# A change to a kernel

A Trainium2 kernel in raw Bass. Each change is traced through the code before it is run; then its result is given, and at the end why.

## The inputs

From the reference program:

~~~python
kernel_name = 'mk_flamingo_gated_d1_seqx_r8_243b42'
~~~

The reference program's inputs, by name, type and shape:

~~~text
x: float32 [8, 128, 512]
ctx_4096: float32 [8, 128, 512]
g_xattn: float32 [1]
g_ffn: float32 [1]
L0_xattn_Wq: float32 [512, 512]
L0_xattn_bq: float32 [512]
L0_xattn_Wk: float32 [512, 128]
L0_xattn_bk: float32 [128]
L0_xattn_Wv: float32 [512, 128]
L0_xattn_bv: float32 [128]
L0_xattn_Wo: float32 [512, 512]
L0_xattn_bo: float32 [512]
L0_ffn_w1: float32 [1792, 512]
L0_ffn_w1_scale: float32 [14, 4]
L0_ffn_w3: float32 [1792, 512]
L0_ffn_w3_scale: float32 [14, 4]
L0_ffn_w2: float32 [512, 1792]
L0_ffn_w2_scale: float32 [4, 14]
~~~

## The kernel

This version passes the check below. Parts that the changes do not touch are left out, as marked.

~~~python
from contextlib import ExitStack
import concourse.bass as bass
from concourse import mybir
F32 = mybir.dt.float32
F32R = mybir.dt.float32r
F16 = mybir.dt.float16
BF16 = mybir.dt.bfloat16
ALU = mybir.AluOpType
ACT = mybir.ActivationFunctionType
AX = mybir.AxisListType
P = 128
NBATCH = 8
DM = 512
KB = DM // P
HEADS = 32
KVH = 8
GJ = HEADS // KVH
DH = DM // HEADS
KVD = KVH * DH
PAIRS = KVH // 2
ROWS = 96
VC = 3 * DH + 1
FF = 1792
NCH = FF // P
HALVES = 2
HT = NBATCH // HALVES
TOK = HT * P
W13 = 2 * KB * P
CW = W13 + DM
NSC = CW // P
CHUNKS = HALVES * NCH
NRAW = 3
NEARLY = 5
NE, NL = 4, 4
EPS = 1e-5
SCALE = DH ** -0.5
KV0, Q0, O0 = 0, KB * 2 * KVD, KB * 2 * KVD + KB * DM
PW = O0 + KB * DM
QH = Q0 + KB * DM // 2
BQ, BK, BO = 0, DM, DM + 2 * KVD
BIAS = BO + DM
GATE, SC = BIAS, BIAS + 2
SMALL = SC + NCH * NSC
def build(nc, x, ctxt, wproj, small, wff, out):
    with ExitStack() as ctx:
        def sb(name, shape, dt=F32):
            return ctx.enter_context(nc.sbuf_tensor(name, shape, dt))
        def sem(name):
            return ctx.enter_context(nc.semaphore(name))
        def need(eng, s, n):
            if isinstance(n, int) and n <= 0:
                return
            eng.wait_ge(s, n)
        def r32(ap):
            return ap.bitcast(F32)
        X = sb("X", [P, NBATCH, DM])
# ... lines 57 to 59 left out
        tg = sb("tg", [P, 2])
        w13H = sb("w13H", [P, 2, W13], F32R)
        w13L = sb("w13L", [P, 2, W13], F32R)
        ps = ctx.enter_context(nc.psum_tensor("ps", [P, 8, 512], F32))
        W0, W1, W2, PVB = (ps[:, 4 + i, :] for i in range(4))
        G = (ps[:, 2, :], W0)
        U = (ps[:, 3, :], W2)
        Y = (ps[:, 0, :], ps[:, 1, :], PVB, W1)
        att = ctx.enter_context(ExitStack())
        def sa(name, shape, dt=F32):
            return att.enter_context(nc.sbuf_tensor(name, shape, dt))
        raw = sa("raw", [P, PW])
        WpH = sa("WpH", [P, PW], F32R)
        WpL = sa("WpL", [P, PW], F32R)
        PH = sa("PH", [P, KVH, GJ * P], F16)
        PL = sa("PL", [P, NL, GJ * P], F16)
        Vp = sa("Vp", [P, NBATCH, KVH, VC + 1], BF16)
        on = sa("on", [P, HEADS, DH])
# ... lines 78 to 90 left out
        xn = sa("xn", [P, DM])
        aTL = sa("aTL", [P, DM], F32R)
        x2n = sa("x2n", [P, DM])
        E = sa("E", [P, NE, GJ * P])
# ... lines 95 to 98 left out
        brow = sa("brow", [P, BIAS], F32R)
        st1, mv1, ve1, rs1 = sa("st1", [P, 6]), sa("mv1", [P, 2]), sa("ve1", [P, 1]), sa("rs1", [P, 1])
        st2, mv2, ve2, rs2 = sa("st2", [P, 6]), sa("mv2", [P, 2]), sa("ve2", [P, 1]), sa("rs2", [P, 1])
        mx = sa("mx", [P, PAIRS, GJ, 2])
        Mtok = sa("Mtok", [P, PAIRS, GJ, 2, 2], F32R)
        vres = sa("vres", [P, KVH, DH])
        rden = sa("rden", [P, HEADS])
        att.close()
        wres = sb("wres", [P, NCH, CW])
        w2H = sb("w2H", [P, 2, DM], F32R)
        w2L = sb("w2L", [P, 2, DM], F32R)
        T = sb("T", [P, 2, TOK])
        A = sb("A", [P, 2, TOK])
# ... lines 112 to 123 left out
        stats1, mean1, ve1_ok, rs1_ok, xn_ok = (sem(n) for n in ("stats1", "mean1", "ve1_ok", "rs1_ok", "xn_ok"))
        stats2, mean2, ve2_ok, rs2_ok, x2n_ok = (sem(n) for n in ("stats2", "mean2", "ve2_ok", "rs2_ok", "x2n_ok"))
# ... lines 126 to 129 left out
        v1_ok, r1_ok, v2_ok, v3_ok = sem("v1_ok"), sem("r1_ok"), sem("v2_ok"), sem("v3_ok")
        kst_ps, kst_ok, qst_ps, qst_ok = sem("kst_ps"), sem("kst_ok"), sem("qst_ps"), sem("qst_ok")
        s_ps, max_ok, mH_ok, mL_ok = sem("s_ps"), sem("max_ok"), sem("mH_ok"), sem("mL_ok")
        mT_ps, mrows = sem("mT_ps"), sem("mrows")
        st_ps, exp_ok, pL_ok = sem("st_ps"), sem("exp_ok"), sem("pL_ok")
        pv_ps, pv_read, on_ok = sem("pv_ps"), sem("pv_read"), sem("on_ok")
        aT_ps, aTH_ok, aTL_ok = sem("aT_ps"), sem("aTH_ok"), sem("aTL_ok")
        o_ps, x2_ok, xcopy_ok = sem("o_ps"), sem("x2_ok"), sem("xcopy_ok")
        x2T_ps, x2H_ok, x2L_ok = sem("x2T_ps"), sem("x2H_ok"), sem("x2L_ok")
        scaled = sem("scaled")
        w13H_ok, w13L_ok, w2H_ok, w2L_ok = sem("w13H_ok"), sem("w13L_ok"), sem("w2H_ok"), sem("w2L_ok")
        g_ps, u_ps, t_ok, a_ok, h_ok, hH_ok, hL_ok = (sem(n) for n in ("g_ps", "u_ps", "t_ok", "a_ok", "h_ok", "hH_ok", "hL_ok"))
        y_used = sem("y_used")
        y_ps, fin_ok, out_done = sem("y_ps"), sem("fin_ok"), sem("out_done")
        block = ctx.enter_context(nc.Block())
        def last(i):
            return isinstance(i, int) and i == NBATCH - 1
        def attention(eng, step):
            for i in (-1, 0):
                step(i, i + 2, i + 1, i if i > -1 else None, None)
            with eng.Fori(1, NBATCH - 2) as i:
                step(i, i + 2, i + 1, i, i - 1)
            for i in (NBATCH - 2, NBATCH - 1):
                step(i, None, i + 1 if i < NBATCH - 1 else None, i, i - 1)
        def feed_forward(eng, ffn):
            for h in range(HALVES):
                c0 = h * NCH
                if h:
                    ffn(h, c0, 0, 0, 1)
                ffn(h, c0 + 1, 1, 1, 2 if h else None)
                with eng.Fori(1, NCH // 2 - 1) as p:
                    ffn(h, c0 + 2 * p, 2 * p, 0, 2 * p + 1)
                    ffn(h, c0 + 2 * p + 1, 2 * p + 1, 1, 2 * p + 2)
                ffn(h, c0 + NCH - 2, NCH - 2, 0, NCH - 1)
                ffn(h, c0 + NCH - 1, NCH - 1, 1, 0 if h < HALVES - 1 else None)
        @block.sync
        def _(sp):
            sp.dma_start(xn[:], x[0]).then_inc(x_in, 16)
            sp.dma_start(raw[:, KV0:Q0], wproj[:, KV0:Q0]).then_inc(wkv_in, 16)
            sp.dma_start(raw[:, Q0:QH], wproj[:, Q0:QH]).then_inc(wq_in, 16)
            sp.dma_start(raw[:, QH:O0], wproj[:, QH:O0]).then_inc(wq2_in, 16)
            sp.dma_start(browf[0:33, :], small[:, 0:BIAS].broadcast_to([33, BIAS])).then_inc(bias_in, 16)
            sp.wait_ge(xT_ps, 1)
            sp.dma_start(xn[:], x[1]).then_inc(x_in, 16)
            sp.dma_start(raw[:, O0:PW], wproj[:, O0:PW]).then_inc(wo_in, 16)
            sp.wait_ge(ctL_ok, 1)
            sp.dma_start(ct[:], ctxt[1]).then_inc(ct_in, 16)
            sp.dma_start(gsc[:], small[:, GATE:SMALL].broadcast_to([P, SMALL - GATE])).then_inc(gsc_in, 16)
            sp.dma_start(X[:], x.rearrange("b p n -> p b n")).then_inc(xres_in, 16)
            with sp.Fori(2, NBATCH) as b:
                sp.wait_ge(ctL_ok, b)
                sp.dma_start(ct[:], ctxt[b]).then_inc(ct_in, 16)
                sp.wait_ge(xT_ps, b)
                sp.dma_start(xn[:], x[b]).then_inc(x_in, 16)
            sp.wait_ge(wpL_ok, 3)
            sp.wait_ge(woL_ok, 1)
# ... lines 186 to 200 left out
        def _(pool):
# ... lines 202 to 217 left out
            pool.memset(unit[:], 1.0).then_inc(consts, 1)
            pool.memset(Vp[:, :, :, 3 * DH:VC], 1.0).then_inc(consts, 1)
            pool.wait_ge(consts, 11)
            pool.wait_ge(ve1_ok, 1)
            pool.tensor_tensor(rs1[:], ve1[:], neghalf[:], ALU.pow).then_inc(rs1_ok, 1)
            pool.wait_ge(ctH_ok, 1)
            pool.tensor_tensor(ctL[:], ct[:], r32(ctH[:]), ALU.subtract).then_inc(ctL_ok, 1)
            def scale(c):
                w = wres[:, c, :].rearrange("p (a n) -> p a n", n=P)
                v = gsc[:, 2 + c * NSC:2 + (c + 1) * NSC].unsqueeze(2).broadcast_to([P, NSC, P])
                pool.wait_ge(wff_in[c], 16)
                pool.tensor_tensor(w, w, v, ALU.mult).then_inc(scaled, 1)
            def step(i, a, f, b, l):
                def low(g):
                    pool.wait_ge(exp_ok, 2 * (8 * b + g + 1))
                    need(pool, pv_ps, 8 * b + g - NL + 1)
                    pool.tensor_tensor(PL[:, g % NL, :], E[:, g % NE, :], PH[:, g, :], ALU.subtract).then_inc(pL_ok, 1)
                if a is not None:
                    pool.wait_ge(ct_in, 16 * (a + 1))
                    need(pool, kv_ps, a)
                    pool.tensor_tensor(ctH[:], ct[:], unit[:].broadcast_to([P, DM]), ALU.mult).then_inc(ctH_ok, 1)
                if isinstance(i, int) and i >= NBATCH - 2:
                    if i == NBATCH - 2:
                        pool.wait_ge(gsc_in, 16)
                    scale(i - NBATCH + 2)
                if b is not None:
                    low(0)
                    low(1)
                if a is not None:
                    need(pool, xn_ok, a)
                    pool.wait_ge(ve1_ok, a + 1)
                    pool.tensor_tensor(rs1[:], ve1[:], neghalf[:], ALU.pow).then_inc(rs1_ok, 1)
                if b is not None:
                    low(2)
                    low(3)
                    low(4)
                if l is not None:
                    need(pool, x2n_ok, l)
                    pool.wait_ge(ve2_ok, l + 1)
                    pool.tensor_tensor(rs2[:], ve2[:], neghalf[:], ALU.pow).then_inc(rs2_ok, 1)
                if b is not None:
                    low(5)
                if a is not None:
                    pool.wait_ge(ctH_ok, a + 1)
                    pool.tensor_tensor(ctL[:], ct[:], r32(ctH[:]), ALU.subtract).then_inc(ctL_ok, 1)
                if isinstance(i, int) and i == -1:
                    pool.wait_ge(wpH_ok, 4)
                    pool.tensor_tensor(WpL[:, O0:PW], raw[:, O0:PW], r32(WpH[:, O0:PW]), ALU.subtract).then_inc(woL_ok, 1)
                if b is not None:
                    low(6)
                    low(7)
            attention(pool, step)
            scale(2)
            pool.wait_ge(ve2_ok, NBATCH)
            pool.wait_ge(x2n_ok, NBATCH - 1)
            pool.tensor_tensor(rs2[:], ve2[:], neghalf[:], ALU.pow).then_inc(rs2_ok, 1)
            for c in range(3, NCH):
                scale(c)
        @block.scalar
        def _(act):
            act.dma_start(ct[:], ctxt[0]).then_inc(ct_in, 16)
            def weights_high(s, c0, c1):
                act.wait_ge(s, 16)
                act.activation(WpH[:, c0:c1], raw[:, c0:c1], ACT.Copy).then_inc(wpH_ok, 1)
            def x_high(a):
                act.wait_ge(xT_ps, a + 1)
                need(act, q_ps, a)
                act.activation(xTH[:], W1, ACT.Copy).then_inc(xTH_ok, 1)
            def k_high(a):
                act.wait_ge(kv_ps, a + 1)
                need(act, ktokL, 2 * a)
                for gg in range(2):
                    act.activation(Ktok[:, :, gg, 0:2, gg, :],
                                   W0[:, 0:KVD].rearrange("p (a g d) -> p a g d", a=PAIRS, g=2)[:, :, gg, :]
                                   .unsqueeze(2).broadcast_to([P, PAIRS, 2, DH]), ACT.Copy).then_inc(ktokH, 1)
            def q_high(a):
                act.wait_ge(q_ps, a + 1)
                need(act, qst_ps, 4 * a)
                need(act, qtokL, a)
                act.activation(Qtok[:, :, 0:3:2, :], W2.rearrange("p (a d) -> p a d", d=32)
                               .unsqueeze(2).broadcast_to([P, PAIRS * GJ, 2, 32]), ACT.Copy).then_inc(qtokH, 1)
            def o_high(l):
                act.wait_ge(aT_ps, l + 1)
                need(act, o_ps, l)
                act.activation(aTH[:], W1, ACT.Copy).then_inc(aTH_ok, 1)
            def x2_high(l):
                act.wait_ge(x2T_ps, l + 1)
                act.activation(x2H[:, :, bass.ds(l * P, P)], W1.rearrange("p (k n) -> p k n", k=KB),
                               ACT.Copy).then_inc(x2H_ok, 1)
            def split13(c, n, s):
                act.wait_ge(scaled, n + 1)
                need(act, u_ps, c - 1)
                act.activation(w13H[:, s, :], wres[:, n, 0:W13], ACT.Copy).then_inc(w13H_ok, 1)
# ... lines 311 to 319 left out
            q_high(0)
            def step(i, a, f, b, l):
                def exps(g):
                    act.wait_ge(st_ps, 8 * b + g + 1)
                    need(act, pL_ok, 8 * b + g - NE + 1)
                    act.activation(E[:, g % NE, :], ps[:, g % 2, :], ACT.Exp, scale=SCALE).then_inc(exp_ok, 1)
                    need(act, pv_ps, 8 * b + g - KVH + 1)
                    act.activation(PH[:, g, :], ps[:, g % 2, :], ACT.Exp, scale=SCALE).then_inc(exp_ok, 1)
                def stack_k(h):
                    act.wait_ge(kst_ps, 4 * f + h + 1)
                    act.activation(Kst[0:ROWS, h, :, :], W0[0:ROWS, 0:2 * P].rearrange("p (g k) -> p g k", g=2),
                                   ACT.Copy).then_inc(kst_ok, 1)
                def stack_q(h):
                    act.wait_ge(qst_ps, 4 * f + h + 1)
                    act.activation(Qst[0:ROWS, h, :], W1[0:ROWS, :], ACT.Copy).then_inc(qst_ok, 1)
                def max_rows(n, h):
                    act.wait_ge(mT_ps, 4 * n + h + 1)
                    act.activation(Qst[ROWS:ROWS + 4, h, :], (W1 if h == 1 else W0)[0:4, :], ACT.Copy).then_inc(mrows, 1)
                if b is not None:
                    max_rows(b, 1)
# ... lines 340 to 384 left out
                if isinstance(i, int) and i == -1:
                    act.wait_ge(gsc_in, 16)
                    act.activation(tg[:], gsc[:, 0:2], ACT.Tanh).then_inc(tanhg, 1)
                if a is not None:
                    k_high(a)
            attention(act, step)
            def tanh(c, s):
                act.wait_ge(g_ps, c + 1)
                need(act, a_ok, c - 1)
                act.activation(T[:, s, :], G[s], ACT.Tanh, scale=0.5).then_inc(t_ok, 1)
            def w2_high(h, c, n, s):
                need(act, y_used, c - 1 - h)
                act.activation(w2H[:, s, :], wres[:, n, W13:CW], ACT.Copy).then_inc(w2H_ok, 1)
            def h_high(c, s):
                act.wait_ge(h_ok, c + 1)
                act.activation(hH[:, s, :], hf[:, s, :], ACT.Copy).then_inc(hH_ok, 1)
            def ffn(h, c, n, s, ahead):
                if ahead is not None:
                    split13(c + 1, ahead, 1 - s)
                tanh(c, s)
                w2_high(h, c, n, s)
                h_high(c, s)
# ... lines 407 to 418 left out
        def _(dve):
            dve.memset(r32(Ktok[:]), 0.0).then_inc(zeros, 1)
            dve.memset(r32(Qst[ROWS:P, 0:2, :]), 0.0).then_inc(zeros, 1)
            def weights_low(n, c0, c1):
                dve.wait_ge(wpH_ok, n)
                dve.tensor_tensor(WpL[:, c0:c1], raw[:, c0:c1], r32(WpH[:, c0:c1]), ALU.subtract).then_inc(wpL_ok, 1)
            def stats(a):
                dve.wait_ge(x_in, 16 * (a + 1))
                dve.bn_stats(st1[:], xn[:]).then_inc(stats1, 1)
                dve.wait_ge(stats1, a + 1)
            def variance(a):
                dve.bn_aggr(mv1[:], st1[:]).then_inc(mean1, 1)
            def epsilon(a):
                dve.wait_ge(mean1, a + 1)
                dve.tensor_scalar(ve1[:], mv1[:, 1:2], EPS, None, ALU.add).then_inc(ve1_ok, 1)
            def normalise(a):
                dve.wait_ge(rs1_ok, a + 1)
                dve.tensor_scalar(xn[:], xn[:], mv1[:, 0:1], rs1[:, 0:1], ALU.subtract, ALU.mult).then_inc(xn_ok, 1)
            def x_low(a):
                dve.wait_ge(xTH_ok, a + 1)
                dve.tensor_tensor(xTL[:], W1, r32(xTH[:]), ALU.subtract).then_inc(xTL_ok, 1)
            def k_low(a):
                dve.wait_ge(ktokH, 2 * a + 2)
                for gg in range(2):
                    dve.tensor_tensor(Ktok[:, :, gg, 2, gg, :],
                                      W0[:, 0:KVD].rearrange("p (a g d) -> p a g d", a=PAIRS, g=2)[:, :, gg, :],
                                      r32(Ktok[:, :, gg, 0, gg, :]), ALU.subtract).then_inc(ktokL, 1)
            def v_first(a):
                dve.tensor_copy(Vp[:, a, :, 0:DH], W0[:, KVD:2 * KVD].rearrange("p (g d) -> p g d", g=KVH)).then_inc(v1_ok, 1)
            def v_rest(a):
                dve.wait_ge(v1_ok, a + 1)
                dve.tensor_tensor(vres[:], W0[:, KVD:2 * KVD].rearrange("p (g d) -> p g d", g=KVH), Vp[:, a, :, 0:DH],
                                  ALU.subtract).then_inc(r1_ok, 1)
            def q_low(a):
                dve.wait_ge(qtokH, a + 1)
                dve.tensor_tensor(Qtok[:, :, 1, :], W2.rearrange("p (a d) -> p a d", d=32),
                                  r32(Qtok[:, :, 0, :]), ALU.subtract).then_inc(qtokL, 1)
            def pv_reduce(b, q):
                dve.wait_ge(pv_ps, 8 * b + 2 * q + 2)
                if q == 0:
                    need(dve, aT_ps, b)
                v = PVB[:, 0:8 * VC].rearrange("p (h c) -> p h c", c=VC)
                dve.tensor_reduce(on[:, 8 * q:8 * q + 8, :], v[:, :, 0:3 * DH].rearrange("p h (t d) -> p h d t", t=3),
                                  AX.X, ALU.add).then_inc(pv_read, 1)
                dve.reciprocal(rden[:, 8 * q:8 * q + 8], v[:, :, 3 * DH]).then_inc(pv_read, 1)
            def pv_norm(b, q):
                o = on[:, 8 * q:8 * q + 8, :]
                dve.wait_ge(pv_read, 2 * (4 * b + q) + 2)
                dve.tensor_tensor(o, o, rden[:, 8 * q:8 * q + 8].unsqueeze(2).broadcast_to([P, 8, DH]),
                                  ALU.mult).then_inc(on_ok, 1)
            def max_reduce(f, h):
                dve.wait_ge(s_ps, 4 * f + h + 1)
                dve.tensor_reduce(mx[:, h, :, :], ps[:, 2:4, :].rearrange("p b (j g k) -> p (b j) g k", j=2, g=2),
                                  AX.X, ALU.max).then_inc(max_ok, 1)
            def max_high(f, h):
                dve.wait_ge(max_ok, 4 * f + h + 1)
                need(dve, mT_ps, 4 * (f - 1) + h + 1)
                dve.tensor_scalar(Mtok[:, h, :, :, 0], mx[:, h, :, :], -1.0, None, ALU.mult).then_inc(mH_ok, 1)
            def max_low(f, h):
                dve.wait_ge(mH_ok, 4 * f + h + 1)
                dve.scalar_tensor_tensor(out=Mtok[:, h, :, :, 1], in0=mx[:, h, :, :], scalar=-1.0,
                                         in1=r32(Mtok[:, h, :, :, 0]), op0=ALU.mult, op1=ALU.subtract).then_inc(mL_ok, 1)
            def attention_low(l):
                dve.wait_ge(aTH_ok, l + 1)
                dve.tensor_tensor(aTL[:], W1, r32(aTH[:]), ALU.subtract).then_inc(aTL_ok, 1)
            def residual(l):
                dve.wait_ge(o_ps, l + 1)
                if isinstance(l, int) and l == 0:
                    dve.wait_ge(xres_in, 16)
                    dve.wait_ge(tanhg, 1)
                need(dve, x2T_ps, l)
                dve.scalar_tensor_tensor(out=x2n[:], in0=W2, scalar=tg[:, 0:1], in1=X[:, l, :],
                                         op0=ALU.mult, op1=ALU.add).then_inc(x2_ok, 1)
            def statistics2(l):
                dve.wait_ge(x2_ok, l + 1)
                dve.bn_stats(st2[:], x2n[:]).then_inc(stats2, 1)
                dve.wait_ge(stats2, l + 1)
            def keep_x2(l):
                dve.tensor_copy(X[:, l, :], x2n[:]).then_inc(xcopy_ok, 1)
            def variance2(l):
                dve.bn_aggr(mv2[:], st2[:]).then_inc(mean2, 1)
            def epsilon2(l):
                dve.wait_ge(mean2, l + 1)
                dve.tensor_scalar(ve2[:], mv2[:, 1:2], EPS, None, ALU.add).then_inc(ve2_ok, 1)
            def normalise2(l):
                dve.wait_ge(rs2_ok, l + 1)
                dve.wait_ge(xcopy_ok, l + 1)
                dve.tensor_scalar(x2n[:], x2n[:], mv2[:, 0:1], rs2[:, 0:1], ALU.subtract, ALU.mult).then_inc(x2n_ok, 1)
            def x2_low(l):
                dve.wait_ge(x2H_ok, l + 1)
                dve.tensor_tensor(x2L[:, :, bass.ds(l * P, P)], W1.rearrange("p (k n) -> p k n", k=KB),
                                  r32(x2H[:, :, bass.ds(l * P, P)]), ALU.subtract).then_inc(x2L_ok, 1)
            def split13(c, n, s):
                dve.wait_ge(w13H_ok, c + 1)
                dve.tensor_tensor(w13L[:, s, :], wres[:, n, 0:W13], r32(w13H[:, s, :]), ALU.subtract).then_inc(w13L_ok, 1)
            dve.wait_ge(consts, 8)
            dve.tensor_copy(identr[:], ident[:]).then_inc(selrows, 1)
            dve.tensor_copy(ones[:], one2[:]).then_inc(selrows, 1)
            stats(0)
            variance(0)
            epsilon(0)
            dve.memset(r32(Qst[ROWS:P, 2:4, :]), 0.0).then_inc(zeros, 1)
            normalise(0)
            weights_low(1, KV0, Q0)
            weights_low(2, Q0, QH)
            x_low(0)
            weights_low(3, QH, O0)
            dve.wait_ge(browH_ok, 1)
            dve.tensor_tensor(brow[32:33, :], browf[32:33, :], r32(brow[32:33, :]), ALU.subtract).then_inc(brow_ok, 1)
            k_low(0)
            v_first(0)
            v_rest(0)
            dve.wait_ge(consts, 11)
            dve.tensor_copy(Kst[ROWS:P, :, :, :], sel[ROWS:P, :, :].unsqueeze(1)
                            .broadcast_to([P - ROWS, PAIRS, 2, P])).then_inc(selrows, 1)
            q_low(0)
            def step(i, a, f, b, l):
# ... lines 536 to 539 left out
                    max_reduce(b, 3)
                if a is not None:
                    stats(a)
                if l is not None:
                    attention_low(l)
                if f is not None:
                    dve.wait_ge(r1_ok, f + 1)
                    dve.tensor_copy(Vp[:, f, :, DH:2 * DH], vres[:]).then_inc(v2_ok, 1)
                if b is not None:
                    max_high(b, 3)
                if a is not None:
                    variance(a)
                    epsilon(a)
                if b is not None:
                    max_low(b, 3)
                if isinstance(i, int) and i == NBATCH - 2:
                    split13(0, 0, 0)
                if a is not None:
                    normalise(a)
                if f is not None:
                    max_reduce(f, 0)
                if b is not None:
                    pv_reduce(b, 0)
                if a is not None:
                    x_low(a)
                if f is not None:
                    dve.wait_ge(v2_ok, f + 1)
                    dve.tensor_tensor(Vp[:, f, :, 2 * DH:3 * DH], vres[:], Vp[:, f, :, DH:2 * DH], ALU.subtract).then_inc(v3_ok, 1)
                if l is not None:
                    residual(l)
                    statistics2(l)
# ... lines 571 to 575 left out
                    max_low(f, 0)
                if l is not None:
                    epsilon2(l)
                    keep_x2(l)
                if b is not None:
                    pv_reduce(b, 1)
                if l is not None:
                    normalise2(l)
                if f is not None:
                    max_reduce(f, 1)
                    max_high(f, 1)
                if b is not None:
                    pv_norm(b, 0)
                if l is not None:
                    x2_low(l)
                if f is not None:
                    max_low(f, 1)
                if b is not None:
                    pv_norm(b, 1)
                    pv_reduce(b, 2)
                if f is not None:
                    max_reduce(f, 2)
                if b is not None:
                    pv_norm(b, 2)
                if a is not None:
                    q_low(a)
                    k_low(a)
                if f is not None:
                    max_high(f, 2)
                if a is not None:
                    v_first(a)
                if f is not None:
                    max_low(f, 2)
                if a is not None:
                    v_rest(a)
            attention(dve, step)
            def final(h):
                for t in range(HT):
                    n = h * HT + t
                    dve.wait_ge(y_ps, n + 1)
                    dve.scalar_tensor_tensor(out=X[:, n, :], in0=Y[t], scalar=tg[:, 1:2], in1=X[:, n, :],
                                             op0=ALU.mult, op1=ALU.add).then_inc(fin_ok, 1)
            def silu(c, s):
                dve.wait_ge(t_ok, c + 1)
                need(dve, h_ok, c - 1)
                dve.scalar_tensor_tensor(out=A[:, s, :], in0=T[:, s, :], scalar=1.0, in1=G[s],
                                         op0=ALU.add, op1=ALU.mult).then_inc(a_ok, 1)
            def gated(c, s):
                dve.wait_ge(u_ps, c + 1)
                dve.wait_ge(a_ok, c + 1)
                need(dve, hL_ok, c - 1)
                dve.scalar_tensor_tensor(out=hf[:, s, :], in0=A[:, s, :], scalar=0.5, in1=U[s],
                                         op0=ALU.mult, op1=ALU.mult).then_inc(h_ok, 1)
            def w2_low(c, n, s):
                dve.wait_ge(w2H_ok, c + 1)
                dve.tensor_tensor(w2L[:, s, :], wres[:, n, W13:CW], r32(w2H[:, s, :]), ALU.subtract).then_inc(w2L_ok, 1)
            def h_low(c, s):
                dve.wait_ge(hH_ok, c + 1)
                dve.tensor_tensor(hL[:, s, :], hf[:, s, :], r32(hH[:, s, :]), ALU.subtract).then_inc(hL_ok, 1)
            def ffn(h, c, n, s, ahead):
                if ahead is not None:
                    split13(c + 1, ahead, 1 - s)
                if isinstance(c, int) and c == NCH:
                    final(0)
                silu(c, s)
                gated(c, s)
                w2_low(c, n, s)
                h_low(c, s)
# ... lines 644 to 650 left out
            w2_low(0, 0, 0)
            residual(l)
            statistics2(l)
            keep_x2(l)
            variance2(l)
            epsilon2(l)
            h_low(0, 0)
            normalise2(l)
            split13(2, 2, 0)
            x2_low(l)
            feed_forward(dve, ffn)
            final(1)
        @block.tensor
        def _(pe):
            def three(out_ap, aH, aL, bH, bL, start, stop):
                pe.matmul(out_ap, aH, bH, start=start, stop=False)
                pe.matmul(out_ap, aH, bL, start=False, stop=False)
                return pe.matmul(out_ap, aL, bH, start=False, stop=stop)
            def turn(out_ap, in_ap):
                if in_ap.dtype == F32R:
                    return pe.matmul(out_ap.bitcast(F32R), in_ap, identr[:], start=True, stop=True, is_transpose=True)
                return pe.matmul(out_ap, in_ap, ident[:], start=True, stop=True, is_transpose=True)
            def turn4(bank, src):
                for k in range(KB):
                    m = turn(bank[:, k * P:(k + 1) * P], src[:, k * P:(k + 1) * P])
                return m
            def project(bank, width, H, L, w0, blocks):
                for k in blocks:
                    c = slice(w0 + k * width, w0 + (k + 1) * width)
                    three(bank[:, 0:width], H[:, k * P:(k + 1) * P], L[:, k * P:(k + 1) * P],
                          WpH[:, c], WpL[:, c], k == 0, False)
            def add_bias(bank, width, b0):
                return pe.matmul(bank[:, 0:width], ones[0:33, :], brow[0:33, b0:b0 + width], start=False, stop=True)
            def g_or_u(c, s, h, which, blocks=range(KB)):
                m0, bank, done = ((0, G[s], g_ps), (KB, U[s], u_ps))[which]
                for k in blocks:
                    w = slice((m0 + k) * P, (m0 + k + 1) * P)
                    t = slice(h * TOK, (h + 1) * TOK)
                    m = three(bank, w13H[:, s, w], w13L[:, s, w], x2H[:, k, t], x2L[:, k, t], k == 0, k == KB - 1)
                if k == KB - 1:
                    m.then_inc(done, 1)
            def values(b, g):
                pe.wait_ge(pL_ok, 8 * b + g + 1)
                if g % 2 == 0:
                    need(pe, pv_read, 2 * (4 * b + g // 2))
                for j in range(GJ):
                    h = (g % 2) * GJ + j
                    o = PVB[:, h * VC:(h + 1) * VC]
                    v = Vp[:, b, g, 0:VC]
                    pe.matmul(o, PH[:, g, j * P:(j + 1) * P], v, start=True, stop=False)
                    m = pe.matmul(o, PL[:, g % NL, j * P:(j + 1) * P], v, start=False, stop=True)
                m.then_inc(pv_ps, 1)
            pe.wait_ge(consts, 11)
            pe.wait_ge(xn_ok, 1)
            turn4(W1, xn).then_inc(xT_ps, 1)
            pe.wait_ge(ctL_ok, 1)
            pe.wait_ge(wpL_ok, 1)
# ... lines 708 to 712 left out
            pe.wait_ge(brow_ok, 1)
            add_bias(W0, 2 * KVD, BK).then_inc(kv_ps, 1)
            pe.wait_ge(wpL_ok, 3)
            project(W2, DM, xTH, xTL, Q0, range(2, KB))
            add_bias(W2, DM, BQ).then_inc(q_ps, 1)
            pe.wait_ge(zeros, 3)
            def step(i, a, f, b, l):
                def scores_t(g):
                    pe.wait_ge(mrows, 4 * b + g // 2 + 1)
                    need(pe, exp_ok, 2 * (8 * b + g - 1))
                    pe.matmul(ps[:, g % 2, :], Kst[:, g // 2, g % 2, :], Qst[:, g // 2, :],
                              start=True, stop=True).then_inc(st_ps, 1)
                def stack_k(h):
                    for gg in range(2):
                        m = turn(W0[0:ROWS, gg * P:(gg + 1) * P],
                                 Ktok[:, h, gg, :, :, :].rearrange("p t g d -> p (t g d)"))
                    m.then_inc(kst_ps, 1)
                def stack_q(h):
                    for j in range(GJ):
                        m = turn(W1[0:ROWS, j * P:(j + 1) * P],
                                 Qtok[:, h * GJ + j, :, :].rearrange("p t d -> p (t d)"))
                    m.then_inc(qst_ps, 1)
                def scores(f, h):
                    pe.wait_ge(kst_ok, 4 * f + h + 1)
                    pe.wait_ge(qst_ok, 4 * f + h + 1)
                    need(pe, max_ok, 4 * f + h)
                    for j in range(GJ):
                        m = pe.matmul(ps[:, 2 + j // 2, (j % 2) * 2 * P:(j % 2 + 1) * 2 * P],
                                      Qst[0:ROWS, h, j * P:(j + 1) * P], Kst[0:ROWS, h, :, :], start=True, stop=True)
                    m.then_inc(s_ps, 1)
                def rows_max(n, h, bank):
                    pe.wait_ge(mL_ok, 4 * n + h + 1)
                    for j in range(GJ):
                        m = turn(bank[0:4, j * P:(j + 1) * P], Mtok[:, h, j, :, :].rearrange("p g t -> p (g t)"))
                    m.then_inc(mT_ps, 1)
# ... lines 748 to 768 left out
                    scores(b, 3)
                if f is not None:
                    pe.wait_ge(ktokL, 2 * f + 2)
                    pe.wait_ge(r1_ok, f + 1)
                    stack_k(0)
                if b is not None:
                    scores_t(2)
                if l is not None:
                    pe.wait_ge(on_ok, 4 * l + 4)
                    if f is not None:
                        pe.wait_ge(qst_ok, 4 * f + 1)
# ... lines 780 to 792 left out
                if b is not None:
                    scores_t(3)
                    pe.wait_ge(v3_ok, b + 1)
                    values(b, 0)
                if f is not None:
# ... lines 798 to 814 left out
                if a is not None:
                    pe.wait_ge(xn_ok, a + 1)
                    if f is not None:
                        pe.wait_ge(qst_ok, 4 * f + 2)
# ... lines 819 to 821 left out
                if l is not None:
                    project(W2, DM, aTH, aTL, O0, range(2, KB))
                    add_bias(W2, DM, BO).then_inc(o_ps, 1)
                if b is not None:
                    if f is not None:
# ... lines 827 to 846 left out
                    scores_t(6)
                if last(i):
                    pe.wait_ge(w13L_ok, 1)
                    pe.wait_ge(max_ok, 4 * NBATCH)
                    g_or_u(0, 0, 0, 0, range(2))
                if a is not None:
                    pe.wait_ge(xTL_ok, a + 1)
                    if l is not None:
                        pe.wait_ge(x2_ok, l + 1)
                    project(W2, DM, xTH, xTL, Q0, range(2))
                if b is not None:
# ... lines 858 to 865 left out
                if l is not None:
                    pe.wait_ge(x2n_ok, l + 1)
                    if f is not None:
                        pe.wait_ge(qst_ok, 4 * f + 3)
                    for k in range(KB):
                        m = turn(W1[:, k * P:(k + 1) * P], x2n[:, k * P:(k + 1) * P])
                    m.then_inc(x2T_ps, 1)
                if a is not None:
                    project(W2, DM, xTH, xTL, Q0, range(2, KB))
                    add_bias(W2, DM, BQ).then_inc(q_ps, 1)
                if b is not None:
                    values(b, 5)
# ... lines 878 to 889 left out
                if a is not None:
# ... lines 891 to 893 left out
                    project(W0, 2 * KVD, ctH, ctL, KV0, range(2))
                    project(W0, 2 * KVD, ctH, ctL, KV0, range(2, KB))
                    add_bias(W0, 2 * KVD, BK).then_inc(kv_ps, 1)
            attention(pe, step)
            def gu(c, s, h):
                pe.wait_ge(w13L_ok, c + 1)
                need(pe, h_ok, c - 1)
                g_or_u(c, s, h, 0)
                g_or_u(c, s, h, 1)
            def y(c, s, start, stop):
                pe.wait_ge(hL_ok, c + 1)
                pe.wait_ge(w2L_ok, c + 1)
                for t in range(HT):
                    w = slice(t * P, (t + 1) * P)
                    m = three(Y[t], hH[:, s, w], hL[:, s, w], w2H[:, s, :], w2L[:, s, :], start, stop)
                    if stop:
                        m.then_inc(y_ps, 1)
                if not stop:
                    m.then_inc(y_used, 1)
# ... lines 913 to 915 left out
            g_or_u(0, 0, 0, 1, range(2, KB))
            pe.wait_ge(on_ok, 4 * NBATCH)
            pe.wait_ge(x2L_ok, l)
            turn4(W1, on[:].rearrange("p h d -> p (h d)")).then_inc(aT_ps, 1)
            pe.wait_ge(w13L_ok, 2)
            pe.wait_ge(mrows, 4 * NBATCH)
            g_or_u(1, 1, 0, 0, range(2))
            pe.wait_ge(aTL_ok, NBATCH)
            pe.wait_ge(x2_ok, l)
            project(W2, DM, aTH, aTL, O0, range(KB))
            add_bias(W2, DM, BO).then_inc(o_ps, 1)
            g_or_u(1, 1, 0, 0, range(2, KB))
            pe.wait_ge(x2_ok, NBATCH)
            g_or_u(1, 1, 0, 1)
            pe.wait_ge(x2n_ok, NBATCH)
            turn4(W1, x2n).then_inc(x2T_ps, 1)
            gu(2, 0, 0)
            pe.wait_ge(exp_ok, 2 * KVH * NBATCH)
            pe.wait_ge(x2L_ok, NBATCH)
            y(0, 0, True, False)
# ... lines 936 to 952 left out
def kernel(**inputs):
# ... lines 954 to 958 left out
    def rows(w):
        return w.reshape(KB, P, w.shape[1]).transpose(1, 0, 2).reshape(P, -1)
    def pairs(w):
        return w.reshape(-1, PAIRS, 2, GJ, DH).transpose(0, 1, 3, 2, 4).reshape(-1, DM)
# ... lines 963 to 973 left out
    args = [nc.dram_tensor("in_" + k, v.shape, F32, kind="ExternalInput").ap() for k, v in arrays.items()]
    out = nc.dram_tensor("out", arrays["x"].shape, F32, kind="ExternalOutput").ap()
# ... lines 976 to 979 left out
~~~

## The check

Each version is built for the chip and then run in the instruction-level simulator with its race detector on. The run must end, and the outputs must be finite and agree with the reference within bounds. A version can fail by a data race, a semaphore race, a deadlock, NaN or inf, wrong values, a read of memory that it has not written, or a refusal by the build. The simulator fills memory that was never written with NaN and refuses most reads of bytes that still belong to an earlier tile. The race detector takes semaphore waits and drains, with what follows from them, as order. Queue order serves between TensorE's matmuls and transposes, except in the row-tile case below; on another engine it does not order a compute instruction's write after an earlier compute instruction's read, whatever the distance. It also counts as data races, when nothing orders them, two engines on one PSUM bank and 32-partition quadrant, reads included; two matmuls from different row tiles of one tiling mode into one bank and quadrant; and two Pool instructions in which different Q7 cores both read or both write the same 16 partitions, the cores being counted from each operand's start partition. A wait on an engine's compute instruction covers its earlier compute instructions. Most reads of SBUF or PSUM bytes last written under another tensor's name are refused, padding included.

## Change 1, to the kernel above

~~~diff
--- before.py
+++ after.py
@@ -65,6 +65,9 @@
         G = (ps[:, 2, :], W0)
         U = (ps[:, 3, :], W2)
         Y = (ps[:, 0, :], ps[:, 1, :], PVB, W1)
+        PVO = PVB[:, 0:8 * VC].rearrange("p (h c) -> p h c", c=VC)
+        MX = PVB[:, 8 * VC:8 * VC + PAIRS * GJ * 2].rearrange("p (h j g) -> p h j g", h=PAIRS, j=GJ)
+        VW = W0[:, KVD:2 * KVD].rearrange("p (g d) -> p g d", g=KVH)
         att = ctx.enter_context(ExitStack())
         def sa(name, shape, dt=F32):
             return att.enter_context(nc.sbuf_tensor(name, shape, dt))
@@ -99,9 +102,7 @@
         brow = sa("brow", [P, BIAS], F32R)
         st1, mv1, ve1, rs1 = sa("st1", [P, 6]), sa("mv1", [P, 2]), sa("ve1", [P, 1]), sa("rs1", [P, 1])
         st2, mv2, ve2, rs2 = sa("st2", [P, 6]), sa("mv2", [P, 2]), sa("ve2", [P, 1]), sa("rs2", [P, 1])
-        mx = sa("mx", [P, PAIRS, GJ, 2])
         Mtok = sa("Mtok", [P, PAIRS, GJ, 2, 2], F32R)
-        vres = sa("vres", [P, KVH, DH])
         rden = sa("rden", [P, HEADS])
         att.close()
         wres = sb("wres", [P, NCH, CW])
@@ -134,7 +135,7 @@
         st_ps, exp_ok, pL_ok = sem("st_ps"), sem("exp_ok"), sem("pL_ok")
         pv_ps, pv_read, on_ok = sem("pv_ps"), sem("pv_read"), sem("on_ok")
         aT_ps, aTH_ok, aTL_ok = sem("aT_ps"), sem("aTH_ok"), sem("aTL_ok")
-        o_ps, x2_ok, xcopy_ok = sem("o_ps"), sem("x2_ok"), sem("xcopy_ok")
+        o_ps, x2_ok = sem("o_ps"), sem("x2_ok")
         x2T_ps, x2H_ok, x2L_ok = sem("x2T_ps"), sem("x2H_ok"), sem("x2L_ok")
         scaled = sem("scaled")
         w13H_ok, w13L_ok, w2H_ok, w2L_ok = sem("w13H_ok"), sem("w13L_ok"), sem("w2H_ok"), sem("w2L_ok")
@@ -220,6 +221,14 @@
             pool.wait_ge(consts, 11)
             pool.wait_ge(ve1_ok, 1)
             pool.tensor_tensor(rs1[:], ve1[:], neghalf[:], ALU.pow).then_inc(rs1_ok, 1)
+            def normalise(a):
+                pool.wait_ge(rs1_ok, a + 1)
+                pool.tensor_scalar(xn[:], xn[:], mv1[:, 0:1], rs1[:, 0:1], ALU.subtract, ALU.mult).then_inc(xn_ok, 1)
+            def normalise2(l):
+                pool.wait_ge(rs2_ok, l + 1)
+                need(pool, x2T_ps, l)
+                pool.tensor_scalar(x2n[:], X[:, l, :], mv2[:, 0:1], rs2[:, 0:1], ALU.subtract, ALU.mult).then_inc(x2n_ok, 1)
+            normalise(0)
             pool.wait_ge(ctH_ok, 1)
             pool.tensor_tensor(ctL[:], ct[:], r32(ctH[:]), ALU.subtract).then_inc(ctL_ok, 1)
             def scale(c):
@@ -247,6 +256,7 @@
                     need(pool, xn_ok, a)
                     pool.wait_ge(ve1_ok, a + 1)
                     pool.tensor_tensor(rs1[:], ve1[:], neghalf[:], ALU.pow).then_inc(rs1_ok, 1)
+                    normalise(a)
                 if b is not None:
                     low(2)
                     low(3)
@@ -255,6 +265,7 @@
                     need(pool, x2n_ok, l)
                     pool.wait_ge(ve2_ok, l + 1)
                     pool.tensor_tensor(rs2[:], ve2[:], neghalf[:], ALU.pow).then_inc(rs2_ok, 1)
+                    normalise2(l)
                 if b is not None:
                     low(5)
                 if a is not None:
@@ -271,6 +282,7 @@
             pool.wait_ge(ve2_ok, NBATCH)
             pool.wait_ge(x2n_ok, NBATCH - 1)
             pool.tensor_tensor(rs2[:], ve2[:], neghalf[:], ALU.pow).then_inc(rs2_ok, 1)
+            normalise2(NBATCH - 1)
             for c in range(3, NCH):
                 scale(c)
         @block.scalar
@@ -431,9 +443,6 @@
             def epsilon(a):
                 dve.wait_ge(mean1, a + 1)
                 dve.tensor_scalar(ve1[:], mv1[:, 1:2], EPS, None, ALU.add).then_inc(ve1_ok, 1)
-            def normalise(a):
-                dve.wait_ge(rs1_ok, a + 1)
-                dve.tensor_scalar(xn[:], xn[:], mv1[:, 0:1], rs1[:, 0:1], ALU.subtract, ALU.mult).then_inc(xn_ok, 1)
             def x_low(a):
                 dve.wait_ge(xTH_ok, a + 1)
                 dve.tensor_tensor(xTL[:], W1, r32(xTH[:]), ALU.subtract).then_inc(xTL_ok, 1)
@@ -444,39 +453,41 @@
                                       W0[:, 0:KVD].rearrange("p (a g d) -> p a g d", a=PAIRS, g=2)[:, :, gg, :],
                                       r32(Ktok[:, :, gg, 0, gg, :]), ALU.subtract).then_inc(ktokL, 1)
             def v_first(a):
-                dve.tensor_copy(Vp[:, a, :, 0:DH], W0[:, KVD:2 * KVD].rearrange("p (g d) -> p g d", g=KVH)).then_inc(v1_ok, 1)
+                dve.tensor_copy(Vp[:, a, :, 0:DH], VW).then_inc(v1_ok, 1)
             def v_rest(a):
                 dve.wait_ge(v1_ok, a + 1)
-                dve.tensor_tensor(vres[:], W0[:, KVD:2 * KVD].rearrange("p (g d) -> p g d", g=KVH), Vp[:, a, :, 0:DH],
-                                  ALU.subtract).then_inc(r1_ok, 1)
+                dve.tensor_tensor(VW, VW, Vp[:, a, :, 0:DH], ALU.subtract).then_inc(r1_ok, 1)
+                dve.wait_ge(r1_ok, a + 1)
+                dve.tensor_copy(Vp[:, a, :, DH:2 * DH], VW).then_inc(v2_ok, 1)
+            def v_last(a):
+                dve.wait_ge(v2_ok, a + 1)
+                dve.tensor_tensor(Vp[:, a, :, 2 * DH:3 * DH], VW, Vp[:, a, :, DH:2 * DH], ALU.subtract).then_inc(v3_ok, 1)
             def q_low(a):
                 dve.wait_ge(qtokH, a + 1)
                 dve.tensor_tensor(Qtok[:, :, 1, :], W2.rearrange("p (a d) -> p a d", d=32),
                                   r32(Qtok[:, :, 0, :]), ALU.subtract).then_inc(qtokL, 1)
             def pv_reduce(b, q):
                 dve.wait_ge(pv_ps, 8 * b + 2 * q + 2)
+                dve.reciprocal(rden[:, 8 * q:8 * q + 8], PVO[:, :, 3 * DH]).then_inc(pv_read, 1)
+                dve.tensor_reduce(PVO[:, :, 0:DH], PVO[:, :, 0:3 * DH].rearrange("p h (t d) -> p h d t", t=3),
+                                  AX.X, ALU.add).then_inc(pv_read, 1)
+            def pv_norm(b, q):
+                dve.wait_ge(pv_read, 2 * (4 * b + q) + 2)
                 if q == 0:
                     need(dve, aT_ps, b)
-                v = PVB[:, 0:8 * VC].rearrange("p (h c) -> p h c", c=VC)
-                dve.tensor_reduce(on[:, 8 * q:8 * q + 8, :], v[:, :, 0:3 * DH].rearrange("p h (t d) -> p h d t", t=3),
-                                  AX.X, ALU.add).then_inc(pv_read, 1)
-                dve.reciprocal(rden[:, 8 * q:8 * q + 8], v[:, :, 3 * DH]).then_inc(pv_read, 1)
-            def pv_norm(b, q):
-                o = on[:, 8 * q:8 * q + 8, :]
-                dve.wait_ge(pv_read, 2 * (4 * b + q) + 2)
-                dve.tensor_tensor(o, o, rden[:, 8 * q:8 * q + 8].unsqueeze(2).broadcast_to([P, 8, DH]),
+                dve.tensor_tensor(on[:, 8 * q:8 * q + 8, :], PVO[:, :, 0:DH], rden[:, 8 * q:8 * q + 8].unsqueeze(2).broadcast_to([P, 8, DH]),
                                   ALU.mult).then_inc(on_ok, 1)
             def max_reduce(f, h):
                 dve.wait_ge(s_ps, 4 * f + h + 1)
-                dve.tensor_reduce(mx[:, h, :, :], ps[:, 2:4, :].rearrange("p b (j g k) -> p (b j) g k", j=2, g=2),
+                dve.tensor_reduce(MX[:, h, :, :], ps[:, 2:4, :].rearrange("p b (j g k) -> p (b j) g k", j=2, g=2),
                                   AX.X, ALU.max).then_inc(max_ok, 1)
             def max_high(f, h):
                 dve.wait_ge(max_ok, 4 * f + h + 1)
                 need(dve, mT_ps, 4 * (f - 1) + h + 1)
-                dve.tensor_scalar(Mtok[:, h, :, :, 0], mx[:, h, :, :], -1.0, None, ALU.mult).then_inc(mH_ok, 1)
+                dve.tensor_scalar(Mtok[:, h, :, :, 0], MX[:, h, :, :], -1.0, None, ALU.mult).then_inc(mH_ok, 1)
             def max_low(f, h):
                 dve.wait_ge(mH_ok, 4 * f + h + 1)
-                dve.scalar_tensor_tensor(out=Mtok[:, h, :, :, 1], in0=mx[:, h, :, :], scalar=-1.0,
+                dve.scalar_tensor_tensor(out=Mtok[:, h, :, :, 1], in0=MX[:, h, :, :], scalar=-1.0,
                                          in1=r32(Mtok[:, h, :, :, 0]), op0=ALU.mult, op1=ALU.subtract).then_inc(mL_ok, 1)
             def attention_low(l):
                 dve.wait_ge(aTH_ok, l + 1)
@@ -486,24 +497,17 @@
                 if isinstance(l, int) and l == 0:
                     dve.wait_ge(xres_in, 16)
                     dve.wait_ge(tanhg, 1)
-                need(dve, x2T_ps, l)
-                dve.scalar_tensor_tensor(out=x2n[:], in0=W2, scalar=tg[:, 0:1], in1=X[:, l, :],
+                dve.scalar_tensor_tensor(out=X[:, l, :], in0=W2, scalar=tg[:, 0:1], in1=X[:, l, :],
                                          op0=ALU.mult, op1=ALU.add).then_inc(x2_ok, 1)
             def statistics2(l):
                 dve.wait_ge(x2_ok, l + 1)
-                dve.bn_stats(st2[:], x2n[:]).then_inc(stats2, 1)
+                dve.bn_stats(st2[:], X[:, l, :]).then_inc(stats2, 1)
                 dve.wait_ge(stats2, l + 1)
-            def keep_x2(l):
-                dve.tensor_copy(X[:, l, :], x2n[:]).then_inc(xcopy_ok, 1)
             def variance2(l):
                 dve.bn_aggr(mv2[:], st2[:]).then_inc(mean2, 1)
             def epsilon2(l):
                 dve.wait_ge(mean2, l + 1)
                 dve.tensor_scalar(ve2[:], mv2[:, 1:2], EPS, None, ALU.add).then_inc(ve2_ok, 1)
-            def normalise2(l):
-                dve.wait_ge(rs2_ok, l + 1)
-                dve.wait_ge(xcopy_ok, l + 1)
-                dve.tensor_scalar(x2n[:], x2n[:], mv2[:, 0:1], rs2[:, 0:1], ALU.subtract, ALU.mult).then_inc(x2n_ok, 1)
             def x2_low(l):
                 dve.wait_ge(x2H_ok, l + 1)
                 dve.tensor_tensor(x2L[:, :, bass.ds(l * P, P)], W1.rearrange("p (k n) -> p k n", k=KB),
@@ -518,7 +522,6 @@
             variance(0)
             epsilon(0)
             dve.memset(r32(Qst[ROWS:P, 2:4, :]), 0.0).then_inc(zeros, 1)
-            normalise(0)
             weights_low(1, KV0, Q0)
             weights_low(2, Q0, QH)
             x_low(0)
@@ -528,6 +531,7 @@
             k_low(0)
             v_first(0)
             v_rest(0)
+            v_last(0)
             dve.wait_ge(consts, 11)
             dve.tensor_copy(Kst[ROWS:P, :, :, :], sel[ROWS:P, :, :].unsqueeze(1)
                             .broadcast_to([P - ROWS, PAIRS, 2, P])).then_inc(selrows, 1)
@@ -542,9 +546,6 @@
                     stats(a)
                 if l is not None:
                     attention_low(l)
-                if f is not None:
-                    dve.wait_ge(r1_ok, f + 1)
-                    dve.tensor_copy(Vp[:, f, :, DH:2 * DH], vres[:]).then_inc(v2_ok, 1)
                 if b is not None:
                     max_high(b, 3)
                 if a is not None:
@@ -554,17 +555,13 @@
                     max_low(b, 3)
                 if isinstance(i, int) and i == NBATCH - 2:
                     split13(0, 0, 0)
-                if a is not None:
-                    normalise(a)
                 if f is not None:
                     max_reduce(f, 0)
                 if b is not None:
                     pv_reduce(b, 0)
+                    pv_norm(b, 0)
                 if a is not None:
                     x_low(a)
-                if f is not None:
-                    dve.wait_ge(v2_ok, f + 1)
-                    dve.tensor_tensor(Vp[:, f, :, 2 * DH:3 * DH], vres[:], Vp[:, f, :, DH:2 * DH], ALU.subtract).then_inc(v3_ok, 1)
                 if l is not None:
                     residual(l)
                     statistics2(l)
@@ -576,27 +573,21 @@
                     max_low(f, 0)
                 if l is not None:
                     epsilon2(l)
-                    keep_x2(l)
                 if b is not None:
                     pv_reduce(b, 1)
-                if l is not None:
-                    normalise2(l)
+                    pv_norm(b, 1)
                 if f is not None:
                     max_reduce(f, 1)
                     max_high(f, 1)
-                if b is not None:
-                    pv_norm(b, 0)
                 if l is not None:
                     x2_low(l)
                 if f is not None:
                     max_low(f, 1)
                 if b is not None:
-                    pv_norm(b, 1)
                     pv_reduce(b, 2)
+                    pv_norm(b, 2)
                 if f is not None:
                     max_reduce(f, 2)
-                if b is not None:
-                    pv_norm(b, 2)
                 if a is not None:
                     q_low(a)
                     k_low(a)
@@ -608,6 +599,7 @@
                     max_low(f, 2)
                 if a is not None:
                     v_rest(a)
+                    v_last(a)
             attention(dve, step)
             def final(h):
                 for t in range(HT):
@@ -651,11 +643,9 @@
             w2_low(0, 0, 0)
             residual(l)
             statistics2(l)
-            keep_x2(l)
             variance2(l)
             epsilon2(l)
             h_low(0, 0)
-            normalise2(l)
             split13(2, 2, 0)
             x2_low(l)
             feed_forward(dve, ffn)
@@ -692,7 +682,7 @@
             def values(b, g):
                 pe.wait_ge(pL_ok, 8 * b + g + 1)
                 if g % 2 == 0:
-                    need(pe, pv_read, 2 * (4 * b + g // 2))
+                    need(pe, on_ok, 4 * b + g // 2)
                 for j in range(GJ):
                     h = (g % 2) * GJ + j
                     o = PVB[:, h * VC:(h + 1) * VC]
@@ -769,7 +759,7 @@
                     scores(b, 3)
                 if f is not None:
                     pe.wait_ge(ktokL, 2 * f + 2)
-                    pe.wait_ge(r1_ok, f + 1)
+                    pe.wait_ge(v3_ok, f + 1)
                     stack_k(0)
                 if b is not None:
                     scores_t(2)
~~~

### Trace

1. The hunks in order.
- New PSUM views: `PVO` is columns 0:392 of `PVB` (bank 7; VC = 49, 8·49 = 392). `MX` is columns 392:424 of the same bank. `VW` is columns 128:256 of `W0` (bank 4).
- SBUF tensors `mx` and `vres` are removed. Semaphore `xcopy_ok` is removed.
- `normalise` and `normalise2` move to Pool. They touch `xn`, `x2n`, `X`, `mv1`, `mv2`, `rs1`, `rs2`, `xn_ok`, `x2n_ok`, `x2T_ps`.
- DVE `v_rest` works in place in `VW`, and `v_last` is new (`r1_ok`, `v2_ok`, `v3_ok`).
- `pv_reduce` reduces in place in `PVO`. `pv_norm` reads `PVO` and writes `on`.
- `max_reduce`, `max_high` and `max_low` use `MX`.
- `residual` writes `X[:, l, :]`, `statistics2` reads it, and `keep_x2` is removed.
- The DVE step is reordered: `pv_norm(b, q)` directly follows `pv_reduce(b, q)`, and `v_last(a)` follows `v_rest(a)`.
- PE `values` waits on `on_ok` instead of `pv_read`. `stack_k(0)` waits on `v3_ok` instead of `r1_ok`.

2. Are the operands legal? The Trainium skill, PSUM — Partial Sum Buffer, states that VectorE writes to PSUM must be of a 4-byte dtype, that a VectorE instruction takes at most one tensor input from PSUM, and that GpSimd has no PSUM access.
- `tensor_tensor(VW, VW, Vp[...])`: F32 output in PSUM, one PSUM input; `Vp` is in SBUF.
- `tensor_reduce(PVO[:, :, 0:DH], ...)` and `tensor_reduce(MX[...], ps[:, 2:4, :])`: F32 output, one input each.
- `max_low`: `in0=MX` is in PSUM, `in1=r32(Mtok...)` is in SBUF.
- Pool's two `tensor_scalar` calls touch only SBUF tensors.
- 424 ≤ 512, so `MX` fits the bank. SBUF use shrinks.

Every new operand meets these rules.

3. The in-place `tensor_reduce` on `PVO`. Output (h, d) lands at column 49h + d. Its inputs are 49h + d, 49h + 16 + d and 49h + 32 + d. An output overwrites only its own first input. The denominator at 49h + 48 lies outside the written columns, so the `reciprocal` issued just before it reads no byte that it writes. How the builder treats this partial overlap is not settled by the printed lines.

4. Does bank 7 stay free of PE while `pv_norm` reads it? `values(b, g)` for even g waits `on_ok >= 4b + g//2`.
- b=0, g=0: no wait.
- b=0, g=2: waits for 1, raised by `pv_norm(0, 0)`.
- b=3, g=4: waits for 14, raised by `pv_norm(3, 1)`.
- b=7, g=6: waits for 31, raised by `pv_norm(7, 2)`.

For odd g there is no `on_ok` wait, but `pv_reduce(b, q)` waits `pv_ps >= 8b + 2q + 2`, which covers both g of the pair. The `PVO` traffic itself is ordered both ways. `pv_norm(b, 0)` keeps `need(dve, aT_ps, b)` ahead of its write to `on`. The calls for q = 3 lie in lines left out.

5. Do the `MX` accesses meet `values` in bank 7? `MX` and the outputs `PVB[:, h * VC:(h + 1) * VC]` use disjoint columns of one bank, on all 128 partitions. The check counts two engines on one bank and quadrant as a race. The Trainium skill, PSUM — Partial Sum Buffer, says a different address in the same bank and quadrant still collides. So every `MX` access needs an order against every `values` matmul.

Trip i=0 has a=2, f=1, b=0, l=None. The printed DVE order, `stats`, `variance` and `epsilon` apart, is `max_reduce(0,3)`, `max_high(0,3)`, `max_low(0,3)`, `max_reduce(1,0)`, `pv_reduce(0,0)`, `pv_norm(0,0)`, `x_low(2)`, lines left out, `max_low(1,0)`, `pv_reduce(0,1)`.

6. Take `max_low(1, 0)` against `values(0, 2)` and `values(0, 3)`.
- `max_low(1,0)` reads `MX[:, 0]` after `dve.wait_ge(mH_ok, 5)`. It stands after `pv_norm(0,0)`, which raises `on_ok` to 1.
- `values(0,2)` waits `pL_ok >= 3` and `on_ok >= 1`. The wait on `on_ok` covers DVE instructions up to `pv_norm(0,0)`, not the later `max_low(1,0)`.
- `pL_ok >= 3` follows from `low(2)`, then `exp_ok >= 6`, then `st_ps >= 3`, then `mrows >= 2`, and so from `mL_ok` of batch 0, h=1. That `max_low` belongs to the previous trip.
- In the other direction, DVE first waits `pv_ps >= 4` in `pv_reduce(0,1)`, after `max_low(1,0)`.

Neither printed chain orders the pair. An order would exist, for example, if PE placed `rows_max(1,0)`, with `mL_ok >= 5`, before `values(0,2)`, or if a DVE wait ahead of `max_low(1,0)` covered `values(0,3)` or a later PE instruction. Those PE lines are left out.

7. The same pattern repeats in the same trip.
- `max_reduce(1,0)` writes `MX` after only `s_ps >= 5`. `values(0,0)` waits `v3_ok >= 1` and `pL_ok >= 1`, and `values(0,1)` waits `pL_ok >= 2`. `scores(1,0)` is not among the printed lines before `values(b, 0)`. If it falls after `values(0,1)` the pair is ordered; otherwise nothing printed orders it.
- After `pv_norm(0,1)` raises `on_ok` to 2, DVE runs `max_reduce(1,1)`, `max_high(1,1)` and `max_low(1,1)`. `values(0,4)` needs only `on_ok >= 2` and `pL_ok >= 5`. `values(0,5)` is printed at the end of the `x2T_ps` and `q_ps` block. DVE's next `pv_ps` wait is 6, in `pv_reduce(0,2)`, after all three.
- After `pv_norm(0,2)` raises `on_ok` to 3, `max_reduce(1,2)`, `max_high(1,2)` and `max_low(1,2)` run while `values(0,6)` and `values(0,7)` are released.
- A middle trip, b=3 and f=4, has the same windows with `on_ok` 13, 14 and 15.
- In the last trip f is None and only `max_*(7,3)` remain.

The diff adds no wait that ties `max_ok`, `mH_ok` or `mL_ok` to `values`. Three windows per trip hold DVE accesses and PE writes to bank 7 with no printed order.

8. `VW` in bank 4. `v_first` follows `k_low`, whose wait `ktokH >= 2a + 2` puts ACT's reads of `W0` first. `v_rest` waits `v1_ok` before its in-place write and `r1_ok` before the copy. `v_last` waits `v2_ok`. PE's `stack_k(0)` overwrites `W0[0:96, 0:256]` after `v3_ok >= f + 1`. For f=0 that is `v_last(0)` in the prologue, and for f=1 it is `v_last(1)` at the end of trip −1. The count matches, and that wait closes the reuse.

9. Pool's `normalise(a)`.
- It waits `rs1_ok >= a + 1`, which orders it after the `pow` on the same engine. That `pow` follows `ve1_ok`, so `mv1` and the `bn_stats` read of `xn` come first.
- `variance(a+1)` rewrites `mv1` after `x_in`. The DMA behind `x_in` waits on `xT_ps`, which follows `xn_ok`. The chain holds.
- `normalise2(l)` waits `rs2_ok` and `x2T_ps >= l`, so PE's transpose of the earlier `x2n` is complete.
- `variance2(l+1)` rewrites `mv2` after DVE's `x2_low(l)`, which waits `x2H_ok`, then `x2T_ps`, then `x2n_ok`.
- All Pool operands start at partition 0, so each core keeps its own partitions.

10. Deadlock. Pool's `low(2)` now stands behind `normalise(a)`, which needs only `ve1_ok`. DVE raises that early in the trip, before any `pv_reduce`. `normalise2(l)` depends on `epsilon2(l)`, the same point the `rs2` `pow` already waited for. `residual` loses `need(dve, x2T_ps, l)`, which guarded only `x2n`; it no longer writes `x2n`. The printed lines show no cycle.

11. Weighing. Steps 4, 8, 9 and 10 close on named waits, and step 2 finds no illegal operand. Steps 5 to 7 leave DVE's `MX` accesses and PE's `values` matmuls in bank 7 without a printed order, first met in trip i=0. A build refusal of the in-place reduce is a smaller possibility. The version is expected to fail with a PSUM bank conflict reported as a data race.

Verdict before the run: it fails with a data race (chance of passing: 7 in 100).

### Result

The version failed with a data race.

~~~text
PsumBankConflict: PSUM bank conflict (core 0): DVE READ(ps) and the earlier PE WRITE(ps) both use PSUM bank 7, partitions 0-31, and nothing orders them: the earlier instruction is PE instruction #128 and engine DVE is only synchronized with PE instructions through #114.
Prior Instruction I-1887 :  PE Matmult out=[dt.float32@ps_set+3584:[[4096, 128], [1, 49]]] in=[dt.bfloat16@Vp_set:[[3200, 128], [1, 49]], dt.float16@PL_set:[[2048, 128], [1, 128]]] start_tensor_calc=False stop_tensor_calc=True tile_size=(128, 128) tile_position=(0, 0) 
Current Instruction I-1080 : DVE TensorScalarPtr wait:S[max_ok]>=4 out=[dt.float32r@Mtok_set+48:[[64, 128], [2, 8]]] in=[dt.float32@ps_set+4000:[[4096, 128], [1, 8]], -1] op0=AluOpType.mult reverse0=False op1=AluOpType.bypass reverse1=False apply_transpose=False is_tensor_scalar_addr=False is_scalar_tensor_tensor=False is_tensor_tensor_scan=False negate_second_output=False  update:S[mH_ok]++1
~~~

## Trying a fix

Steps 5 to 7 found this bank sharing. The pair reported is `max_high(0, 3)`, reading column 416 of bank 7, against PE #128 in `values(0, 0)`; DVE is synchronized only through #114. The `MX` line set it off; an SBUF `MX` removes all such pairs.

~~~diff
--- before.py
+++ after.py
@@ -67,5 +67,4 @@
         Y = (ps[:, 0, :], ps[:, 1, :], PVB, W1)
         PVO = PVB[:, 0:8 * VC].rearrange("p (h c) -> p h c", c=VC)
-        MX = PVB[:, 8 * VC:8 * VC + PAIRS * GJ * 2].rearrange("p (h j g) -> p h j g", h=PAIRS, j=GJ)
         VW = W0[:, KVD:2 * KVD].rearrange("p (g d) -> p g d", g=KVH)
         att = ctx.enter_context(ExitStack())
@@ -103,4 +102,5 @@
         st1, mv1, ve1, rs1 = sa("st1", [P, 6]), sa("mv1", [P, 2]), sa("ve1", [P, 1]), sa("rs1", [P, 1])
         st2, mv2, ve2, rs2 = sa("st2", [P, 6]), sa("mv2", [P, 2]), sa("ve2", [P, 1]), sa("rs2", [P, 1])
+        MX = sa("mx", [P, PAIRS, GJ, 2])
         Mtok = sa("Mtok", [P, PAIRS, GJ, 2, 2], F32R)
         rden = sa("rden", [P, HEADS])
~~~

With `MX` in SBUF, the maxima no longer touch bank 7, and `values` shares it only with `PVO`, ordered by `pv_ps` and `on_ok`. The tensor costs 128 bytes per partition, less than the 512 that `vres` freed, and restores the old place of `Mtok`. The in-place `tensor_reduce` and the moved normalisations may still hide a fault, as may left-out lines; passing is more likely than not. Chance of passing: 77 in 100.

The patched version stopped with an error in the simulator.

~~~text
RuntimeError: an output partially overlaps an input of the same instruction, and the engine reads and writes as it goes rather than reading the whole input first, so it would read bytes it has already written. Use disjoint tensors, an exact alias, or a layout whose writes trail its reads.
~~~

### A second try, on top of the first

No bank 7 conflict is reported now; a second fault shows, which the first stop hid and step 3 left open. The message names no instruction. Among the printed operands, the `tensor_reduce` of `pv_reduce` fits: it writes columns 49h to 49h+15 while its input takes 49h to 49h+47 of `PVO`, neither disjoint nor an exact alias. `VW`, `xn` and `X` are rewritten in place element for element, so they are exact aliases. The change set this off by sending the sums back into `PVO`. A disjoint target is needed: 392 columns leave only 120 in the bank and the sums need 128, so they go to `on`, which `pv_norm` then scales as an exact alias. The wait on `aT_ps` moves ahead of that write to `on`.

~~~diff
--- before.py
+++ after.py
@@ -470,11 +470,12 @@
                 dve.wait_ge(pv_ps, 8 * b + 2 * q + 2)
                 dve.reciprocal(rden[:, 8 * q:8 * q + 8], PVO[:, :, 3 * DH]).then_inc(pv_read, 1)
-                dve.tensor_reduce(PVO[:, :, 0:DH], PVO[:, :, 0:3 * DH].rearrange("p h (t d) -> p h d t", t=3),
+                if q == 0:
+                    need(dve, aT_ps, b)
+                dve.tensor_reduce(on[:, 8 * q:8 * q + 8, :], PVO[:, :, 0:3 * DH].rearrange("p h (t d) -> p h d t", t=3),
                                   AX.X, ALU.add).then_inc(pv_read, 1)
             def pv_norm(b, q):
                 dve.wait_ge(pv_read, 2 * (4 * b + q) + 2)
-                if q == 0:
-                    need(dve, aT_ps, b)
-                dve.tensor_tensor(on[:, 8 * q:8 * q + 8, :], PVO[:, :, 0:DH], rden[:, 8 * q:8 * q + 8].unsqueeze(2).broadcast_to([P, 8, DH]),
+                o = on[:, 8 * q:8 * q + 8, :]
+                dve.tensor_tensor(o, o, rden[:, 8 * q:8 * q + 8].unsqueeze(2).broadcast_to([P, 8, DH]),
                                   ALU.mult).then_inc(on_ok, 1)
             def max_reduce(f, h):
~~~

The reduce then reads PSUM and writes SBUF, and `pv_norm` multiplies `on` by `rden` with input and output the same elements, so no printed partial overlap remains. The `aT_ps` wait stands before the first write to `on`, and `pv_read` still rises by two per call. PE keeps its `on_ok` wait, which is later than needed but safe. The remaining risk lies in later parts of the run not yet reached, such as Pool's `normalise2`. Chance of passing: 80 in 100.

The patched version passed the check.

The run confirms both patches together; the patched version was not run on a chip. They cure the bank conflict and remove the overlap that the simulator refused, giving up the SBUF saving of `mx` and the in-place sum. `values` still waits for `on_ok`, though `pv_read` now covers its bank.

"A disjoint target is needed" is false: the message also allows "a layout whose writes trail its reads". "`values` shares it only with `PVO`" is false: `y` and `final` use `PVB` too.

## Why change 1 failed

The deciding rule is from the Trainium skill, PSUM — Partial Sum Buffer: two engines collide on one bank and quadrant even at disjoint columns. Before the change the maxima lay in SBUF. On a chip an overlap in time raises `PSUM_COLLISION` and can corrupt the maxima read (not run).

The second rule is the simulator's, as its message puts it: where the engine reads and writes as it goes rather than reading the whole input first, an output may not partially overlap an input of the same instruction unless its writes trail its reads. By step 3's count each sum overwrites only its own first input, yet the simulator refused the layout; no run shows that a chip would go wrong on it. Earlier the sums went to a separate SBUF tensor.

The trace in hindsight. Step 5 decided it: `MX` shares bank 7 with the `values` outputs and needs an order against each matmul. Steps 6 and 7 did not test the reported pair.

Step 7 is false in "Three windows per trip": trip 0 has a fourth, since `max_high(b, 3)` is unordered against `values(b, 0)`. The windows it named would be the same fault, but the message does not report them, and the patched version has no `MX` access in bank 7. Step 7 also missed that `max_high(1, 2)` and `max_low(1, 2)` follow `k_low(2)`, whose wait `ktokH >= 6` leads to `kv_ps >= 3` at the end of PE's trip 0 and so covers every `values` call issued before it.

Steps 6 and 7 rested on left-out lines. Step 10's "before any `pv_reduce`" is false in trips 1 to 5: `epsilon(a)` follows `attention_low(l)`, which depends on `on_ok` at 4l + 4, so the left-out `pv_reduce` and `pv_norm` for q = 3 of batch l must come before it on DVE. This did not decide the result. Step 3 counted the overlap rightly but left its treatment open, and step 11 looked for a refusal by the build. The build accepted the version; the simulator stopped on the overlap once the bank conflict was gone.

To carry over. When a scratch tensor moves from SBUF into spare columns of a PSUM bank, list every access that another engine makes to that bank and quadrant, reads included, and check each new access against it in both directions, from the first trip, where `need` skips waits of count 0. When the output of a `tensor_reduce`, or of an elementwise instruction outside VectorE's two-port perf modes, moves into the bytes of its input, check that the two are an exact alias or that the writes trail the reads; otherwise keep them disjoint.
